# A change to a kernel

A Trainium2 kernel in raw Bass. Each change is traced through the code before it is run; then its result is given, and at the end why.

## The inputs

From the reference program:

~~~python
kernel_name = 'mk_cond_resid_d4_seqx_r8_9d43b2'
~~~

The reference program's inputs, by name, type and shape:

~~~text
x: float32 [2, 512, 128]
cond_8: float32 [2, 8]
L0_cond_skill_gate: float32 [8, 128, 512]
L0_cond_skill_up: float32 [8, 128, 512]
L0_cond_skill_down: float32 [8, 512, 128]
L0_cond_shared_gate: float32 [128, 512]
L0_cond_shared_up: float32 [128, 512]
L0_cond_shared_down: float32 [512, 128]
L1_cond_W_base: float32 [128, 128]
L1_cond_b_base: float32 [128]
L1_cond_As: float32 [8, 16, 128]
L1_cond_Bs: float32 [8, 128, 16]
L2_cond_weight: float32 [8, 128, 128]
L2_cond_mask: float32 [128, 128]
L2_cond_bias: float32 [128]
L3_cond_W_up: float32 [8, 256, 128]
L3_cond_b_up: float32 [8, 256]
L3_cond_W_gate: float32 [8, 256, 128]
L3_cond_b_gate: float32 [8, 256]
L3_cond_W_down: float32 [8, 128, 256]
L3_cond_b_down: float32 [8, 128]
~~~

## The kernel

This version passes the check below.

~~~python
import concourse.bass as bass
from concourse import mybir
from contextlib import ExitStack
def build(nc, x, cond, sk_gate, sk_up, sk_down, sh_gate, sh_up, sh_down, W_base, b_base, As, Bs,
          weight, mask, bias, W_up, b_up, W_gate, b_gate, W_down, b_down, out):
    F32, F32R, U32 = mybir.dt.float32, mybir.dt.float32r, mybir.dt.uint32
    ALU, ACT, AX = mybir.AluOpType, mybir.ActivationFunctionType, mybir.AxisListType
    B, S, D = x.shape
    E, _, I = sk_gate.shape
    R = As.shape[1]
    H = W_up.shape[1]
    P = 128
    J = S // P
    C = I // P
    HC = H // P
    TOP = 2
    LORA_SCALE = 32.0 / R
    ROUTE_SCALE = 1.0 / 12
    assert D == P and E * R == P and E == 8
    BLOCKS = [(0, 0), (0, 1)] + [(1 + TOP * b + k, b) for b in range(B) for k in range(TOP)]
    SETS = 1 + TOP * B
    STEPS = len(BLOCKS) * C
    FIRST_STEPS = (B + TOP) * C
    LAG = 2
    GATE, UP, DOWN = range(3)
    RING = 3
    WARM_BEFORE_X, WARM_AFTER_X = 5, 2
    ROUTE_STEPS = 5
    FOLDS = [P >> k for k in range(1, P.bit_length())]
    GELU_AHEAD = (1, STEPS - 1)
    EXPERT = 2
    MIX = 3
    PREP = MIX + E + 1
    PAIR = 2
    OUT_PARTS = B * J // PAIR
    X1_STEP = PREP + 9
    assert X1_STEP >= FIRST_STEPS - 1 + LAG
    ctx = ExitStack()
    with ctx:
        def sb(name, shape, dt=F32):
            return ctx.enter_context(nc.sbuf_tensor(name, shape, dt))
        def ps(name):
            return ctx.enter_context(nc.psum_tensor(name, [P, 512], F32))
        def sem(name):
            return ctx.enter_context(nc.semaphore(name))
        ident = sb("ident", [P, P])
        cond_all = sb("cond_all", [P, B, E])
        top_val = sb("top_val", [P, B, 8])
        top_idx = sb("top_idx", [P, B, 8], U32)
        neg_max = sb("neg_max", [P, B])
        top_exp = sb("top_exp", [P, B, TOP])
        exp_sum = sb("exp_sum", [P, B, 1])
        exp_inv = sb("exp_inv", [P, B, 1])
        w_norm = sb("w_norm", [P, B, TOP])
        w_stop = sb("w_stop", [P, B, TOP])
        w_route = sb("w_route", [P, B, TOP])
        x_tok = sb("x_tok", [P, B, S])
        xT_hi = sb("xT_hi", [P, B, S], F32R)
        xT_lo = sb("xT_lo", [P, B, S], F32R)
        w_raw = sb("w_raw", [P, SETS, 3, I])
        w_hi = sb("w_hi", [P, SETS, 3, I], F32R)
        w_lo = sb("w_lo", [P, SETS, 3, I], F32R)
        gelu = sb("gelu", [P, 2, S])
        hid = sb("hid", [P, RING, S])
        hid_hi = sb("hid_hi", [P, RING, S], F32R)
        hid_lo = sb("hid_lo", [P, RING, S], F32R)
        base_sb = sb("base_sb", [P, P])
        b1_col = sb("b1_col", [P, 1])
        b1_wide = sb("b1_wide", [P, P])
        as_sb = sb("as_sb", [P, P])
        bs_sb = sb("bs_sb", [P, E, R])
        bs_mix = sb("bs_mix", [P, B, E, R])
        bsT = sb("bsT", [P, B, P])
        mix_w = sb("mix_w", [P, E, P])
        mask_sb = sb("mask_sb", [P, P])
        mix_acc = sb("mix_acc", [P, B, P])
        A1T = sb("A1T", [P, B, P])
        A2 = sb("A2", [P, B, P])
        QT_hi = sb("QT_hi", [P, B, P], F32R)
        QT_lo = sb("QT_lo", [P, B, P], F32R)
        Q_sp = sb("Q_sp", [P, B, 2, P], F32R)
        cb_row = sb("cb_row", [P, B, P])
        upgate_raw = sb("upgate_raw", [P, B, 2 * HC, P])
        down_raw = sb("down_raw", [P, B, P, HC])
        bug_col = sb("bug_col", [P, B, 2, HC])
        row_bias = sb("row_bias", [P, B, 2, P])
        bias_prod = sb("bias_prod", [P, B, 2 * HC, P])
        out_bias = sb("out_bias", [P, B, P])
        upgateT_hi = sb("upgateT_hi", [P, B, 2 * HC * P], F32R)
        upgateT_lo = sb("upgateT_lo", [P, B, 2 * HC * P], F32R)
        downT_sp = sb("downT_sp", [P, B, HC, 2, P], F32R)
        R_hi = sb("R_hi", [P, B, 2 * HC * P], F32R)
        R_lo = sb("R_lo", [P, B, 2 * HC * P], F32R)
        ug_bias = sb("ug_bias", [P, B, 2 * HC])
        x1_hi = sb("x1_hi", [P, B, S], F32R)
        x1_lo = sb("x1_lo", [P, B, S], F32R)
        silu = sb("silu", [P, HC, S])
        hid3 = sb("hid3", [P, HC, S])
        hid3_hi = sb("hid3_hi", [P, B, HC, S], F32R)
        hid3_lo = sb("hid3_lo", [P, B, HC, S], F32R)
        result = gelu
        zeros = sb("zeros", [P, P], F32R)
        table_scratch = sb("table_scratch", [P, 4])
        gate_ps = [ps("gate_ps0"), ps("gate_ps1")]
        up_ps = [ps("up_ps0"), ps("up_ps1")]
        acc_ps = [ps("acc_ps0"), ps("acc_ps1")]
        work_ps = [ps("work_ps0"), ps("work_ps1")]
        cond_in = sem("cond_in")
        x_in = [sem(f"x_in{b}") for b in range(B)]
        w_in = [[sem(f"w_in{s}_{m}") for m in range(3)] for s in range(SETS)]
        l1_in, l2_in = sem("l1_in"), sem("l2_in")
        l3_in = [sem(f"l3_in{b}") for b in range(B)]
        stored = [sem(f"stored{k}") for k in range(OUT_PARTS)]
        ident_set, ident_ready = sem("ident_set"), sem("ident_ready")
        bs_mix_ready = sem("bs_mix_ready")
        base_ready, b1_wide_ready = sem("base_ready"), sem("b1_wide_ready")
        top_found, neg_max_ready, top_exp_ready = sem("top_found"), sem("neg_max_ready"), sem("top_exp_ready")
        route_step = sem("route_step")
        zeros_ready = sem("zeros_ready")
        scratch_ready, tables_loaded = sem("scratch_ready"), sem("tables_loaded")
        xT_ready, xT_hi_ready, xT_lo_ready = sem("xT_ready"), sem("xT_hi_ready"), sem("xT_lo_ready")
        w_hi_ready = [[sem(f"w_hi_ready{s}_{m}") for m in range(3)] for s in range(SETS)]
        w_lo_ready = [[sem(f"w_lo_ready{s}_{m}") for m in range(3)] for s in range(SETS)]
        gate_ready, up_ready, down_done = sem("gate_ready"), sem("up_ready"), sem("down_done")
        gelu_ready, hid_ready = sem("gelu_ready"), sem("hid_ready")
        hid_hi_ready, hid_lo_ready = sem("hid_hi_ready"), sem("hid_lo_ready")
        mix_step, masked_ready = sem("mix_step"), sem("masked_ready")
        prep_mm = sem("prep_mm")
        bsT_ready, A2_ready, A1T_ready = sem("bsT_ready"), sem("A2_ready"), sem("A1T_ready")
        QT_hi_ready, QT_lo_ready = sem("QT_hi_ready"), sem("QT_lo_ready")
        Q_hi_ready, Q_lo_ready = sem("Q_hi_ready"), sem("Q_lo_ready")
        cb_row_ready, out_bias_ready = sem("cb_row_ready"), sem("out_bias_ready")
        bias_fold = [sem(f"bias_fold{b}") for b in range(B)]
        upgateT_hi_ready, upgateT_lo_ready = sem("upgateT_hi_ready"), sem("upgateT_lo_ready")
        downT_hi_ready, downT_lo_ready = sem("downT_hi_ready"), sem("downT_lo_ready")
        R_hi_ready, R_lo_ready = sem("R_hi_ready"), sem("R_lo_ready")
        ug_bias_ready = sem("ug_bias_ready")
        x1_hi_ready, x1_lo_ready = sem("x1_hi_ready"), sem("x1_lo_ready")
        up3_ready, gate3_ready = sem("up3_ready"), sem("gate3_ready")
        silu_ready, hid3_ready = sem("silu_ready"), sem("hid3_ready")
        hid3_hi_ready, hid3_lo_ready = sem("hid3_hi_ready"), sem("hid3_lo_ready")
        out_ready, corr_ready, result_ready = sem("out_ready"), sem("corr_ready"), sem("result_ready")
        (ST_BS, ST_A, ST_Q, ST_BIAS, ST_UGT0, ST_UGT1, ST_DNT, ST_R0, ST_R1) = range(9)
        def f32(ap):
            return ap.bitcast(F32)
        def corr(k):
            return mix_w[:, k * PAIR:(k + 1) * PAIR, :]
        def step_parts(n):
            s, b = BLOCKS[n // C]
            return s, b, n % C
        def tail_banks(u, c):
            return {(0, 0): work_ps, (0, 1): (up_ps[0], gate_ps[0]),
                    (1, 0): (acc_ps[1], gate_ps[1]), (1, 1): work_ps}[u, c]
        def out_bank(u, k):
            return ((acc_ps[0], up_ps[1]), (up_ps[0], gate_ps[0]))[u][k][:, :].rearrange("p (j m d) -> p j m d", j=PAIR, m=2)
        block = ctx.enter_context(nc.Block())
        @block.sync
        def _(sp):
            def load_x(b):
                sp.dma_start(x_tok[:, b, :], x[b, :, :].rearrange("(p j) d -> p (j d)", j=J)).then_inc(x_in[b], 16)
            load_x(0)
            sp.dma_start(w_raw[:, 0, GATE, :], sh_gate).then_inc(w_in[0][GATE], 16)
            sp.dma_start(cond_all[:, :, :], cond.rearrange("b e -> (b e)").partition_broadcast(P)).then_inc(cond_in, 16)
            sp.dma_start(w_raw[:, 0, UP, :], sh_up).then_inc(w_in[0][UP], 16)
            load_x(1)
            sp.dma_start(w_raw[:, 0, DOWN, :].rearrange("p (c h) -> p c h", c=C),
                         sh_down.rearrange("(c p) h -> p c h", p=P)).then_inc(w_in[0][DOWN], 16)
            def load_expert(s, e):
                one = bass.ds(e, 1)
                for m, w in ((GATE, sk_gate), (UP, sk_up)):
                    sp.dma_start(w_raw[:, s, m, :], w[one, :, :].rearrange("e h i -> h (e i)")).then_inc(w_in[s][m], 16)
                sp.dma_start(w_raw[:, s, DOWN, :].rearrange("p (c h) -> p c h", c=C),
                             sk_down[one, :, :].rearrange("e (c p) h -> p (e c) h", p=P)).then_inc(w_in[s][DOWN], 16)
            def load_l3(b, e):
                one = bass.ds(e, 1)
                for m, w in ((0, W_up), (1, W_gate)):
                    sp.dma_start(upgate_raw[:, b, m * HC:(m + 1) * HC, :],
                                 w[one, :, :].rearrange("e (p c) d -> p (e c) d", c=HC)).then_inc(l3_in[b], 16)
                sp.dma_start(down_raw[:, b, :, :],
                             W_down[one, :, :].rearrange("e d (p c) -> d (e p) c", c=HC)).then_inc(l3_in[b], 16)
                for m, v in ((0, b_up), (1, b_gate)):
                    sp.dma_start(bug_col[:, b, m, :],
                                 v[one, :].rearrange("e (p c) -> p (e c)", c=HC)).then_inc(l3_in[b], 16)
                sp.dma_start(row_bias[:, b, 1, :],
                             b_down[one, :].rearrange("e d -> (e d)").partition_broadcast(P)).then_inc(l3_in[b], 16)
            sp.wait_ge(top_found, B)
            first = [sp.value_load(top_idx[0:1, b, 0:1], min_val=0, max_val=E - 1) for b in range(B)]
            second = [sp.value_load(top_idx[0:1, b, 1:2], min_val=0, max_val=E - 1) for b in range(B)]
            load_expert(1, first[0])
            with nc.allow_non_contiguous_dma(reason="128 single values"):
                sp.dma_start(b1_col[:, :], b_base.rearrange("(o a) -> o a", a=1)).then_inc(l1_in, 16)
            sp.dma_start(as_sb[:, :], As.rearrange("e r c -> (e r) c")).then_inc(l1_in, 16)
            sp.dma_start(bs_sb[:, :, :], Bs.rearrange("e o r -> o e r")).then_inc(l1_in, 16)
            sp.dma_start(base_sb[:, :], W_base).then_inc(l1_in, 16)
            sp.dma_start(mix_w[:, :, :], weight.rearrange("g o t -> o g t")).then_inc(l2_in, 16)
            sp.dma_start(mask_sb[:, :], mask).then_inc(l2_in, 16)
            load_expert(2, second[0])
            for b in range(B):
                sp.dma_start(row_bias[:, b, 0, :], bias.partition_broadcast(P)).then_inc(l3_in[b], 16)
                load_l3(b, first[b])
            load_expert(3, first[1])
            load_expert(4, second[1])
            for k in range(OUT_PARTS):
                u, lo = k // PAIR, k % PAIR * PAIR * D
                sp.wait_ge(result_ready, k + 1)
                sp.dma_start(out[u, :, :].rearrange("(p j) d -> p (j d)", j=J)[:, lo:lo + PAIR * D],
                             result[:, u, lo:lo + PAIR * D]).then_inc(stored[k], 16)
            for k in range(OUT_PARTS):
                sp.wait_ge(stored[k], 16)
        @block.gpsimd
        def _(pool):
            nc.gpsimd.memset(ident[:, :], 0.0).then_inc(ident_set, 1)
            pool.wait_ge(ident_set, 1)
            nc.gpsimd.affine_select(out=ident[:, :], in_=ident[:, :], compare_op=ALU.not_equal, fill=1.0, base=0,
                                    pattern=[[-1, P]], channel_multiplier=1).then_inc(ident_ready, 1)
            def split_weight(s, m):
                pool.wait_ge(w_hi_ready[s][m], 1)
                nc.gpsimd.tensor_tensor(w_lo[:, s, m, :], w_raw[:, s, m, :], f32(w_hi[:, s, m, :]),
                                        ALU.subtract).then_inc(w_lo_ready[s][m], 1)
            split_weight(0, DOWN)
            for m in range(3):
                split_weight(1, m)
            pool.wait_ge(l1_in, 16 * 4)
            pool.wait_ge(cond_in, 16)
            for b in range(B):
                nc.gpsimd.tensor_tensor(bs_mix[:, b, :, :], bs_sb[:, :, :],
                                        cond_all[:, b, :].unsqueeze(2).to_broadcast([P, E, R]),
                                        ALU.mult).then_inc(bs_mix_ready, 1)
            nc.gpsimd.tensor_tensor(base_sb[:, :], base_sb[:, :], ident[:, :], ALU.add).then_inc(base_ready, 1)
            nc.gpsimd.tensor_copy(b1_wide[:, :], b1_col[:, 0:1].to_broadcast([P, P])).then_inc(b1_wide_ready, 1)
            for m in range(3):
                split_weight(2, m)
            for s in range(3, SETS):
                for m in range(3):
                    split_weight(s, m)
            pool.wait_ge(cb_row_ready, 1)
            for b in range(B):
                pool.wait_ge(l3_in[b], 16 * 7)
                nc.gpsimd.tensor_tensor(bias_prod[:, b, :, :], upgate_raw[:, b, :, :],
                                        cb_row[:, b, :].unsqueeze(1).to_broadcast([P, 2 * HC, P]),
                                        ALU.mult).then_inc(bias_fold[b], 1)
                nc.gpsimd.tensor_tensor(out_bias[:, b, :], cb_row[:, b, :], row_bias[:, b, 1, :],
                                        ALU.add).then_inc(out_bias_ready, 1)
            for fold, half in enumerate(FOLDS):
                for b in range(B):
                    pool.wait_ge(bias_fold[b], fold + 1)
                    nc.gpsimd.tensor_tensor(bias_prod[:, b, :, 0:half], bias_prod[:, b, :, 0:half],
                                            bias_prod[:, b, :, half:2 * half], ALU.add).then_inc(bias_fold[b], 1)
            for b in range(B):
                pool.wait_ge(bias_fold[b], len(FOLDS) + 1)
                nc.gpsimd.tensor_tensor(ug_bias[:, b, :], bias_prod[:, b, :, 0], bug_col[:, b, :, :].rearrange("p m c -> p (m c)"),
                                        ALU.add).then_inc(ug_bias_ready, 1)
            pool.wait_ge(hid3_hi_ready, HC + 1)
            nc.gpsimd.tensor_tensor(hid3_lo[:, 1, 0, :], hid3[:, 0, :], f32(hid3_hi[:, 1, 0, :]),
                                    ALU.subtract).then_inc(hid3_lo_ready, 1)
        @block.scalar
        def _(act):
            def route_exp():
                act.wait_ge(neg_max_ready, 1)
                for b in range(B):
                    nc.scalar.activation(top_exp[:, b, :], top_val[:, b, 0:TOP], ACT.Exp,
                                         bias=neg_max[:, b:b + 1]).then_inc(top_exp_ready, 1)
            def split_x(b):
                act.wait_ge(xT_ready, b + 1)
                nc.scalar.activation(xT_hi[:, b, :], acc_ps[b][:, :], ACT.Copy).then_inc(xT_hi_ready, 1)
            def split_weight(s, m):
                act.wait_ge(w_in[s][m], 16)
                nc.scalar.activation(w_hi[:, s, m, :], w_raw[:, s, m, :], ACT.Copy).then_inc(w_hi_ready[s][m], 1)
            act.wait_ge(scratch_ready, 1)
            nc.scalar.activation(table_scratch[:, 1:2], table_scratch[:, 0:1], ACT.Exp).then_inc(tables_loaded, 1)
            split_x(0)
            route_exp()
            split_weight(0, UP)
            nc.scalar.activation(table_scratch[:, 2:3], table_scratch[:, 0:1], ACT.Gelu_apprx_tanh).then_inc(tables_loaded, 1)
            def prepare(n):
                k = n - EXPERT
                if 0 <= k < 3 * (SETS - 1):
                    split_weight(1 + k // 3, k % 3)
                if n == PREP + ST_BS:
                    act.wait_ge(prep_mm, ST_BS + 1)
                    nc.scalar.activation(bsT[:, :, :], work_ps[0][:, 0:B * P], ACT.Copy, scale=LORA_SCALE).then_inc(bsT_ready, 1)
            def leave_work_banks(n):
                if n == PREP + ST_Q:
                    act.wait_ge(prep_mm, ST_Q + 1)
                    nc.scalar.activation(QT_hi[:, :, :], work_ps[0][:, 0:B * P], ACT.Copy).then_inc(QT_hi_ready, 1)
                    nc.scalar.activation(Q_sp[:, :, 0, :], work_ps[0][:, B * P:2 * B * P].rearrange("p (b d) -> p b d", b=B),
                                         ACT.Copy).then_inc(Q_hi_ready, 1)
                for b in range(B):
                    if n == PREP + ST_UGT0 + b:
                        act.wait_ge(prep_mm, ST_UGT0 + b + 1)
                        nc.scalar.activation(upgateT_hi[:, b, :], work_ps[b][:, :], ACT.Copy).then_inc(upgateT_hi_ready, 1)
                if n == PREP + ST_DNT:
                    act.wait_ge(prep_mm, ST_DNT + 1)
                    nc.scalar.activation(downT_sp[:, :, :, 0, :], work_ps[0][:, :].rearrange("p (b c d) -> p b c d", b=B, c=HC),
                                         ACT.Copy).then_inc(downT_hi_ready, 1)
                for b in range(B):
                    if n == PREP + ST_R0 + b:
                        act.wait_ge(prep_mm, ST_R0 + b + 1)
                        nc.scalar.activation(R_hi[:, b, :], work_ps[1 - b][:, :], ACT.Copy).then_inc(R_hi_ready, 1)
            def split_x1(u):
                if u == 0:
                    act.wait_ge(down_done, FIRST_STEPS)
                else:
                    act.wait_ge(down_done, STEPS)
                nc.scalar.activation(x1_hi[:, u, :], acc_ps[u][:, :], ACT.Copy).then_inc(x1_hi_ready, 1)
            def tail_silu(u, c):
                act.wait_ge(up3_ready, HC * u + c + 1)
                if (u, c) == (0, 0):
                    act.wait_ge(ug_bias_ready, B)
                if u:
                    act.wait_ge(hid3_ready, c + 1)
                nc.scalar.activation(silu[:, c, :], tail_banks(u, c)[0][:, :], ACT.Silu,
                                     bias=ug_bias[:, u, c:c + 1]).then_inc(silu_ready, 1)
            def tail_hid_hi(u, c):
                act.wait_ge(hid3_ready, HC * u + c + 1)
                nc.scalar.activation(hid3_hi[:, u, c, :], hid3[:, c, :], ACT.Copy).then_inc(hid3_hi_ready, 1)
            def gelu_gate(n):
                act.wait_ge(gate_ready, n + 1)
                if n >= 2:
                    act.wait_ge(hid_ready, n - 1)
                nc.scalar.activation(gelu[:, n % 2, :], gate_ps[n % 2][:, :], ACT.Gelu_apprx_tanh).then_inc(gelu_ready, 1)
            def hid_high(n):
                act.wait_ge(hid_ready, n + 1)
                if n >= RING:
                    act.wait_ge(down_done, n - RING + 1)
                nc.scalar.activation(hid_hi[:, n % RING, :], hid[:, n % RING, :], ACT.Copy).then_inc(hid_hi_ready, 1)
            for n in range(STEPS):
                if n not in GELU_AHEAD:
                    gelu_gate(n)
                if n == 0:
                    split_x(1)
                prepare(n)
                if n + 1 in GELU_AHEAD:
                    gelu_gate(n + 1)
                if n < STEPS - 1:
                    hid_high(n)
                leave_work_banks(n)
                if n == X1_STEP:
                    split_x1(0)
            act.wait_ge(ug_bias_ready, B)
            nc.scalar.activation(table_scratch[:, 3:4], ug_bias[:, 0, 0:1], ACT.Silu).then_inc(tables_loaded, 1)
            tail_silu(0, 0)
            split_x1(1)
            tail_silu(0, 1)
            tail_hid_hi(0, 1)
            tail_silu(1, 0)
            tail_silu(1, 1)
            tail_hid_hi(1, 1)
        @block.vector
        def _(dve):
            nc.vector.memset(zeros[:, :].bitcast(F32), 0.0).then_inc(zeros_ready, 1)
            nc.vector.memset(table_scratch[:, 0:1], 0.0).then_inc(scratch_ready, 1)
            def route_weights(step):
                if step == 0:
                    dve.wait_ge(top_exp_ready, B)
                    op = nc.vector.tensor_tensor(exp_sum[:, :, :], top_exp[:, :, 0:1], top_exp[:, :, 1:2], ALU.add)
                else:
                    dve.wait_ge(route_step, B + step)
                if step == 1:
                    op = nc.vector.reciprocal(exp_inv[:, :, :], exp_sum[:, :, :])
                if step == 2:
                    op = nc.vector.tensor_tensor(w_norm[:, :, :], top_exp[:, :, :], exp_inv[:, :, :].to_broadcast([P, B, TOP]), ALU.mult)
                if step == 3:
                    op = nc.vector.tensor_scalar(w_stop[:, :, :], w_norm[:, :, :], 1.0 - ROUTE_SCALE, None, ALU.mult)
                if step == 4:
                    op = nc.vector.scalar_tensor_tensor(w_route[:, :, :], w_norm[:, :, :], ROUTE_SCALE, w_stop[:, :, :],
                                                        ALU.mult, ALU.add)
                op.then_inc(route_step, 1)
            def split_x(b):
                dve.wait_ge(xT_hi_ready, b + 1)
                nc.vector.tensor_tensor(xT_lo[:, b, :], acc_ps[b][:, :], f32(xT_hi[:, b, :]),
                                        ALU.subtract).then_inc(xT_lo_ready, 1)
            def split_shared(m, lo, hi):
                dve.wait_ge(w_hi_ready[0][m], 1 if lo == 0 or m != GATE else 2)
                nc.vector.tensor_tensor(w_lo[:, 0, m, lo:hi], w_raw[:, 0, m, lo:hi], f32(w_hi[:, 0, m, lo:hi]),
                                        ALU.subtract).then_inc(w_lo_ready[0][m], 1)
            dve.wait_ge(w_in[0][GATE], 16)
            nc.vector.tensor_copy(w_hi[:, 0, GATE, 0:P], w_raw[:, 0, GATE, 0:P]).then_inc(w_hi_ready[0][GATE], 1)
            split_shared(GATE, 0, P)
            dve.wait_ge(cond_in, 16)
            for b in range(B):
                nc.vector.max(top_val[:, b, :], cond_all[:, b, :]).then_inc(route_step, 1)
            dve.wait_ge(route_step, B)
            for b in range(B):
                nc.vector.max_index(top_idx[:, b, :], top_val[:, b, :], cond_all[:, b, :]).then_inc(top_found, 1)
            nc.vector.tensor_scalar(neg_max[:, :], top_val[:, :, 0], -1.0, None, ALU.mult).then_inc(neg_max_ready, 1)
            split_x(0)
            split_shared(UP, 0, P)
            nc.vector.tensor_copy(w_hi[:, 0, GATE, P:I], w_raw[:, 0, GATE, P:I]).then_inc(w_hi_ready[0][GATE], 1)
            split_shared(GATE, P, I)
            split_shared(UP, P, I)
            dve.wait_ge(w_in[0][DOWN], 16)
            nc.vector.tensor_copy(w_hi[:, 0, DOWN, :], w_raw[:, 0, DOWN, :]).then_inc(w_hi_ready[0][DOWN], 1)
            def mix(g):
                for b in range(B):
                    y = cond_all[:, b, g:g + 1]
                    if g == 0:
                        dve.wait_ge(l2_in, 16 * 2)
                        op = nc.vector.tensor_scalar(mix_acc[:, b, :], mix_w[:, g, :], y, None, ALU.mult)
                    else:
                        dve.wait_ge(mix_step, B * (g - 1) + b + 1)
                        op = nc.vector.scalar_tensor_tensor(mix_acc[:, b, :], mix_w[:, g, :], y, mix_acc[:, b, :],
                                                            ALU.mult, ALU.add)
                    op.then_inc(mix_step, 1)
            def prepare(n):
                if 1 <= n <= ROUTE_STEPS:
                    route_weights(n - 1)
                if MIX <= n < MIX + E:
                    mix(n - MIX)
                if n == MIX + E:
                    dve.wait_ge(mix_step, B * E)
                    nc.vector.tensor_tensor(mix_acc[:, :, :], mix_acc[:, :, :],
                                            mask_sb[:, :].unsqueeze(1).to_broadcast([P, B, P]),
                                            ALU.mult).then_inc(masked_ready, 1)
            def leave_work_banks(n):
                if n == PREP + ST_A:
                    dve.wait_ge(prep_mm, ST_A + 1)
                    nc.vector.tensor_tensor(A2[:, :, :], work_ps[0][:, B * P:2 * B * P].rearrange("p (b o) -> p b o", b=B),
                                            ident[:, :].unsqueeze(1).to_broadcast([P, B, P]),
                                            ALU.add).then_inc(A2_ready, 1)
                    dve.wait_ge(base_ready, 1)
                    nc.vector.tensor_tensor(A1T[:, :, :], work_ps[1][:, 0:B * P].rearrange("p (b c) -> p b c", b=B),
                                            base_sb[:, :].unsqueeze(1).to_broadcast([P, B, P]),
                                            ALU.add).then_inc(A1T_ready, 1)
                if n == PREP + ST_Q:
                    dve.wait_ge(Q_hi_ready, 1)
                    nc.vector.tensor_tensor(Q_sp[:, :, 1, :], work_ps[0][:, B * P:2 * B * P].rearrange("p (b d) -> p b d", b=B),
                                            f32(Q_sp[:, :, 0, :]), ALU.subtract).then_inc(Q_lo_ready, 1)
                if n == PREP + ST_BIAS:
                    dve.wait_ge(QT_hi_ready, 1)
                    nc.vector.tensor_tensor(QT_lo[:, :, :], work_ps[0][:, 0:B * P].rearrange("p (b d) -> p b d", b=B),
                                            f32(QT_hi[:, :, :]), ALU.subtract).then_inc(QT_lo_ready, 1)
                    dve.wait_ge(prep_mm, ST_BIAS + 1)
                    dve.wait_ge(l3_in[0], 16 * 7)
                    nc.vector.tensor_tensor(cb_row[:, :, :], work_ps[1][:, 0:B * P].rearrange("p (b d) -> p b d", b=B),
                                            row_bias[:, 0:1, 0, :].to_broadcast([P, B, P]), ALU.add).then_inc(cb_row_ready, 1)
                for b in range(B):
                    if n == PREP + ST_UGT0 + b:
                        dve.wait_ge(upgateT_hi_ready, b + 1)
                        nc.vector.tensor_tensor(upgateT_lo[:, b, :], work_ps[b][:, :], f32(upgateT_hi[:, b, :]),
                                                ALU.subtract).then_inc(upgateT_lo_ready, 1)
                if n == PREP + ST_DNT:
                    dve.wait_ge(downT_hi_ready, 1)
                    for b in range(B):
                        nc.vector.tensor_tensor(downT_sp[:, b, :, 1, :],
                                                work_ps[0][:, b * HC * P:(b + 1) * HC * P].rearrange("p (c d) -> p c d", c=HC),
                                                f32(downT_sp[:, b, :, 0, :]), ALU.subtract).then_inc(downT_lo_ready, 1)
                for b in range(B):
                    if n == PREP + ST_R0 + b:
                        dve.wait_ge(R_hi_ready, b + 1)
                        nc.vector.tensor_tensor(R_lo[:, b, :], work_ps[1 - b][:, :], f32(R_hi[:, b, :]),
                                                ALU.subtract).then_inc(R_lo_ready, 1)
            def hid_high(n):
                dve.wait_ge(hid_ready, n + 1)
                dve.wait_ge(hid_hi_ready, n)
                if n >= RING:
                    dve.wait_ge(down_done, n - RING + 1)
                nc.vector.tensor_copy(hid_hi[:, n % RING, :], hid[:, n % RING, :]).then_inc(hid_hi_ready, 1)
            def hid_low(n):
                dve.wait_ge(hid_hi_ready, n + 1)
                if n >= RING:
                    dve.wait_ge(down_done, n - RING + 1)
                nc.vector.tensor_tensor(hid_lo[:, n % RING, :], hid[:, n % RING, :], f32(hid_hi[:, n % RING, :]),
                                        ALU.subtract).then_inc(hid_lo_ready, 1)
            def split_x1(u):
                dve.wait_ge(x1_hi_ready, u + 1)
                nc.vector.tensor_tensor(x1_lo[:, u, :], acc_ps[u][:, :], f32(x1_hi[:, u, :]),
                                        ALU.subtract).then_inc(x1_lo_ready, 1)
            def tail_hid(u, c):
                dve.wait_ge(gate3_ready, HC * u + c + 1)
                dve.wait_ge(silu_ready, HC * u + c + 1)
                if u:
                    dve.wait_ge(hid3_lo_ready, c + 1)
                nc.vector.scalar_tensor_tensor(hid3[:, c, :], tail_banks(u, c)[1][:, :],
                                               ug_bias[:, u, HC + c:HC + c + 1], silu[:, c, :],
                                               ALU.add, ALU.mult).then_inc(hid3_ready, 1)
            def tail_hid_hi(u, c):
                dve.wait_ge(hid3_ready, HC * u + c + 1)
                nc.vector.tensor_copy(hid3_hi[:, u, c, :], hid3[:, c, :]).then_inc(hid3_hi_ready, 1)
            def tail_hid_lo(u, c):
                dve.wait_ge(hid3_hi_ready, HC * u + c + 1)
                if (u, c) == (1, 1):
                    dve.wait_ge(hid3_lo_ready, HC + 1)
                nc.vector.tensor_tensor(hid3_lo[:, u, c, :], hid3[:, c, :], f32(hid3_hi[:, u, c, :]),
                                        ALU.subtract).then_inc(hid3_lo_ready, 1)
            def tail_low_order(k):
                dve.wait_ge(out_ready, k + 1)
                if k == 0:
                    dve.wait_ge(out_bias_ready, B)
                u = k // PAIR
                nc.vector.tensor_tensor(corr(k), out_bank(u, k % PAIR)[:, :, 1, :],
                                        out_bias[:, u, :].unsqueeze(1).to_broadcast([P, PAIR, D]),
                                        ALU.add).then_inc(corr_ready, 1)
            def tail_result(k):
                dve.wait_ge(corr_ready, k + 1)
                u, cols = k // PAIR, slice(k % PAIR * PAIR * D, (k % PAIR + 1) * PAIR * D)
                nc.vector.tensor_tensor(result[:, u, cols].rearrange("p (j d) -> p j d", d=D),
                                        out_bank(u, k % PAIR)[:, :, 0, :], corr(k),
                                        ALU.add).then_inc(result_ready, 1)
            def hidden(n):
                s, b, c = step_parts(n)
                dve.wait_ge(gelu_ready, n + 1)
                dve.wait_ge(up_ready, n + 1)
                if s == 0:
                    op = nc.vector.tensor_tensor(hid[:, n % RING, :], up_ps[n % 2][:, :], gelu[:, n % 2, :], ALU.mult)
                else:
                    k = (s - 1) % TOP
                    if n == B * C:
                        dve.wait_ge(route_step, B + ROUTE_STEPS)
                    op = nc.vector.scalar_tensor_tensor(hid[:, n % RING, :], up_ps[n % 2][:, :], w_route[:, b, k:k + 1],
                                                        gelu[:, n % 2, :], ALU.mult, ALU.mult)
                op.then_inc(hid_ready, 1)
            for n in range(STEPS):
                hidden(n)
                if n == 0:
                    split_x(1)
                if n == STEPS - 1:
                    hid_high(n)
                if n < PREP + ST_Q:
                    leave_work_banks(n)
                if n:
                    hid_low(n - 1)
                prepare(n)
                if n >= PREP + ST_Q:
                    leave_work_banks(n)
                if n == X1_STEP:
                    split_x1(0)
            hid_low(STEPS - 1)
            tail_hid(0, 0)
            tail_hid_hi(0, 0)
            tail_hid_lo(0, 0)
            split_x1(1)
            tail_hid(0, 1)
            tail_hid_lo(0, 1)
            tail_hid(1, 0)
            tail_hid_hi(1, 0)
            tail_hid(1, 1)
            tail_low_order(0)
            tail_low_order(1)
            tail_hid_lo(1, 1)
            tail_result(0)
            tail_result(1)
            tail_low_order(2)
            tail_low_order(3)
            tail_result(2)
            tail_result(3)
        @block.tensor
        def _(pe):
            def product(dst, w_pair, v_pair, start, stop):
                nc.tensor.matmul(dst, w_pair[0], v_pair[0], start=start, stop=False)
                nc.tensor.matmul(dst, w_pair[1], v_pair[0], start=False, stop=False)
                return nc.tensor.matmul(dst, w_pair[0], v_pair[1], start=False, stop=stop)
            def turn_x(b):
                pe.wait_ge(x_in[b], 16)
                for j in range(J):
                    last = nc.tensor.matmul(acc_ps[b][:, j * P:(j + 1) * P], x_tok[:, b, j * P:(j + 1) * P], ident[:, :],
                                            is_transpose=True, start=j == 0, stop=j == J - 1)
                last.then_inc(xT_ready, 1)
            def hidden(n):
                s, b, c = step_parts(n)
                xT = (xT_hi[:, b, :], xT_lo[:, b, :])
                cols = slice(c * P, (c + 1) * P)
                for m, banks, read, done in ((GATE, gate_ps, gelu_ready, gate_ready), (UP, up_ps, hid_ready, up_ready)):
                    dst, w = banks[n % 2][:, :], (w_hi[:, s, m, cols], w_lo[:, s, m, cols])
                    parts = 1 if s or c == 0 else 2
                    if n >= 2:
                        pe.wait_ge(read, n - 1)
                    if c < 2:
                        pe.wait_ge(w_hi_ready[s][m], parts if m == GATE else 1)
                    nc.tensor.matmul(dst, w[0], xT[0], start=True, stop=False)
                    if c < 2:
                        pe.wait_ge(w_lo_ready[s][m], parts)
                    nc.tensor.matmul(dst, w[1], xT[0], start=False, stop=False)
                    if c == 0 and s == 0:
                        pe.wait_ge(xT_lo_ready, b + 1)
                    nc.tensor.matmul(dst, w[0], xT[1], start=False, stop=True).then_inc(done, 1)
            def down(n):
                s, b, c = step_parts(n)
                cols = slice(c * P, (c + 1) * P)
                if c == 0:
                    pe.wait_ge(w_hi_ready[s][DOWN], 1)
                    pe.wait_ge(w_lo_ready[s][DOWN], 1)
                if n in (0, C):
                    pe.wait_ge(xT_lo_ready, b + 1)
                closes = n + 1 in (FIRST_STEPS, STEPS)
                w_h, w_l = w_hi[:, s, DOWN, cols], w_lo[:, s, DOWN, cols]
                pe.wait_ge(hid_hi_ready, n + 1)
                nc.tensor.matmul(acc_ps[b][:, :], w_h, hid_hi[:, n % RING, :], start=False, stop=False,
                                 skip_group_check=True)
                nc.tensor.matmul(acc_ps[b][:, :], w_l, hid_hi[:, n % RING, :], start=False, stop=False,
                                 skip_group_check=True)
                pe.wait_ge(hid_lo_ready, n + 1)
                nc.tensor.matmul(acc_ps[b][:, :], w_h, hid_lo[:, n % RING, :], start=False,
                                 stop=closes, skip_group_check=True).then_inc(down_done, 1)
            def prepare(n):
                if n == PREP + ST_BS:
                    pe.wait_ge(l1_in, 16 * 4)
                    pe.wait_ge(bs_mix_ready, B)
                    for b in range(B):
                        last = nc.tensor.transpose(work_ps[0][:, b * P:(b + 1) * P],
                                                   bs_mix[:, b, :, :].rearrange("o e r -> o (e r)"), ident[:, :])
                    last.then_inc(prep_mm, 1)
                if n == PREP + ST_A:
                    pe.wait_ge(bsT_ready, 1)
                    for b in range(B):
                        nc.tensor.matmul(work_ps[1][:, b * P:(b + 1) * P], bsT[:, b, :], as_sb[:, :], start=True, stop=True)
                    pe.wait_ge(masked_ready, 1)
                    for b in range(B):
                        last = nc.tensor.transpose(work_ps[0][:, (B + b) * P:(B + b + 1) * P], mix_acc[:, b, :], ident[:, :])
                    last.then_inc(prep_mm, 1)
                if n == PREP + ST_Q:
                    pe.wait_ge(A2_ready, 1)
                    pe.wait_ge(A1T_ready, 1)
                    for b in range(B):
                        nc.tensor.matmul(work_ps[0][:, b * P:(b + 1) * P], A2[:, b, :], A1T[:, b, :], start=True, stop=True)
                    for b in range(B):
                        last = nc.tensor.matmul(work_ps[0][:, (B + b) * P:(B + b + 1) * P], A1T[:, b, :], A2[:, b, :],
                                                start=True, stop=True)
                    last.then_inc(prep_mm, 1)
                if n == PREP + ST_BIAS:
                    pe.wait_ge(b1_wide_ready, 1)
                    nc.tensor.matmul(work_ps[1][:, 0:B * P], b1_wide[:, :], A2[:, :, :].rearrange("p b d -> p (b d)"),
                                     start=True, stop=True).then_inc(prep_mm, 1)
                if n in (PREP + ST_UGT0, PREP + ST_UGT1):
                    b = n - PREP - ST_UGT0
                    pe.wait_ge(l3_in[b], 16 * 7)
                    if b == 0:
                        pe.wait_ge(QT_lo_ready, 1)
                        pe.wait_ge(Q_lo_ready, 1)
                    else:
                        pe.wait_ge(cb_row_ready, 1)
                    for k in range(2 * HC):
                        last = nc.tensor.transpose(work_ps[b][:, k * P:(k + 1) * P], upgate_raw[:, b, k, :], ident[:, :])
                    last.then_inc(prep_mm, 1)
                if n == PREP + ST_DNT:
                    pe.wait_ge(upgateT_lo_ready, 1)
                    for b in range(B):
                        for c in range(HC):
                            k = b * HC + c
                            last = nc.tensor.transpose(work_ps[0][:, k * P:(k + 1) * P], down_raw[:, b, :, c], ident[:, :])
                    last.then_inc(prep_mm, 1)
                if n in (PREP + ST_R0, PREP + ST_R1):
                    b = n - PREP - ST_R0
                    pe.wait_ge(upgateT_lo_ready, B)
                    if b == 1:
                        pe.wait_ge(downT_lo_ready, B)
                    product(work_ps[1 - b][:, :], (QT_hi[:, b, :], QT_lo[:, b, :]), (upgateT_hi[:, b, :], upgateT_lo[:, b, :]),
                            True, True).then_inc(prep_mm, 1)
            def tail_up_gate(u, c):
                up, gate = tail_banks(u, c)
                x1 = (x1_hi[:, u, :], x1_lo[:, u, :])
                if c == 0:
                    pe.wait_ge(x1_hi_ready, u + 1)
                    pe.wait_ge(x1_lo_ready, u + 1)
                if (u, c) == (0, 0):
                    pe.wait_ge(R_lo_ready, B)
                if (u, c) == (0, 1):
                    pe.wait_ge(gelu_ready, STEPS - 1)
                    pe.wait_ge(hid_ready, STEPS - 1)
                if (u, c) == (1, 0):
                    pe.wait_ge(gelu_ready, STEPS)
                if (u, c) == (1, 1):
                    pe.wait_ge(hid3_ready, 1)
                for dst, k, done in ((up, c, up3_ready), (gate, HC + c, gate3_ready)):
                    cols = slice(k * P, (k + 1) * P)
                    product(dst[:, :], (R_hi[:, u, cols], R_lo[:, u, cols]), x1, True, True).then_inc(done, 1)
            def out_tiles(u, v_hi, v_lo, w_sp, start, stop, ready=None):
                for j in range(J):
                    k, first, last = j // PAIR, j % PAIR == 0, j % PAIR == PAIR - 1
                    tile, cols = out_bank(u, k)[:, j % PAIR, :, :], slice(j * P, (j + 1) * P)
                    nc.tensor.matmul(tile, v_hi[:, cols], w_sp, start=start and first, stop=False)
                    mm = nc.tensor.matmul(tile[:, 1, :], v_lo[:, cols], w_sp[:, 0, :], start=False, stop=stop and last)
                    if ready and last:
                        mm.then_inc(ready, 1)
            def tail_residual(u):
                if u == 0:
                    pe.wait_ge(Q_lo_ready, 1)
                    pe.wait_ge(x1_lo_ready, 1)
                    pe.wait_ge(hid_ready, STEPS)
                else:
                    pe.wait_ge(hid3_ready, 2)
                out_tiles(u, x1_hi[:, u, :], x1_lo[:, u, :], Q_sp[:, u, :, :], True, False)
            def tail_down(u, c):
                pe.wait_ge(hid3_hi_ready, HC * u + c + 1)
                pe.wait_ge(hid3_lo_ready, HC * u + c + 1)
                if (u, c) == (0, 0):
                    pe.wait_ge(downT_lo_ready, B)
                end = c == HC - 1
                out_tiles(u, hid3_hi[:, u, c, :], hid3_lo[:, u, c, :], downT_sp[:, u, c, :, :], False, end,
                          out_ready if end else None)
            def warm_up(count):
                for _ in range(count):
                    nc.tensor.matmul(gate_ps[1][:, :].rearrange("p (j d) -> p j d", j=J), zeros[:, :],
                                     zeros[:, :].unsqueeze(1).to_broadcast([P, J, P]), start=True, stop=True)
            pe.wait_ge(zeros_ready, 1)
            warm_up(WARM_BEFORE_X)
            pe.wait_ge(ident_ready, 1)
            turn_x(0)
            warm_up(WARM_AFTER_X)
            pe.wait_ge(xT_hi_ready, 1)
            for n in range(STEPS):
                hidden(n)
                if n == 0:
                    turn_x(1)
                if n >= LAG:
                    down(n - LAG)
                prepare(n)
            tail_up_gate(0, 0)
            tail_residual(0)
            down(STEPS - 2)
            down(STEPS - 1)
            tail_up_gate(0, 1)
            tail_down(0, 0)
            tail_up_gate(1, 0)
            tail_up_gate(1, 1)
            tail_down(0, 1)
            tail_residual(1)
            tail_down(1, 0)
            tail_down(1, 1)
_INS = ['x', 'cond_8', 'L0_cond_skill_gate', 'L0_cond_skill_up', 'L0_cond_skill_down', 'L0_cond_shared_gate',
        'L0_cond_shared_up', 'L0_cond_shared_down', 'L1_cond_W_base', 'L1_cond_b_base', 'L1_cond_As', 'L1_cond_Bs',
        'L2_cond_weight', 'L2_cond_mask', 'L2_cond_bias', 'L3_cond_W_up', 'L3_cond_b_up', 'L3_cond_W_gate',
        'L3_cond_b_gate', 'L3_cond_W_down', 'L3_cond_b_down']
def kernel(**inputs):
    import numpy as _np
    import concourse.bacc as _bacc
    from concourse import mybir as _mybir
    from concourse.bass_utils import run_bass_kernel_spmd as _run
    nc = _bacc.Bacc("TRN2", target_bir_lowering=False, num_devices=1)
    arrays, args = {}, []
    for name in _INS:
        a = _np.ascontiguousarray(inputs[name])
        arrays[f"in_{name}_dram"] = a
        args.append(nc.dram_tensor(f"in_{name}_dram", a.shape, _mybir.dt.from_np(a.dtype), kind="ExternalInput").ap())
    out = nc.dram_tensor("out_0_dram", inputs["x"].shape, _mybir.dt.from_np(_np.dtype("float32")), kind="ExternalOutput").ap()
    build(nc, *args, out)
    r = _run(nc, [arrays], core_ids=[0])
    return r.results[0]["out_0_dram"]
~~~

## The check

Each version is built for the chip and then run in the instruction-level simulator with its race detector on. The run must end, and the outputs must be finite and agree with the reference within bounds. A version can fail by a data race, a semaphore race, a deadlock, NaN or inf, wrong values, a read of memory that it has not written, or a refusal by the build. The simulator fills memory that was never written with NaN and refuses most reads of bytes that still belong to an earlier tile. The race detector takes semaphore waits and drains, with what follows from them, as order. Queue order serves between TensorE's matmuls and transposes, except in the row-tile case below; on another engine it does not order a compute instruction's write after an earlier compute instruction's read, whatever the distance. It also counts as data races, when nothing orders them, two engines on one PSUM bank and 32-partition quadrant, reads included; two matmuls from different row tiles of one tiling mode into one bank and quadrant; and two Pool instructions in which different Q7 cores both read or both write the same 16 partitions, the cores being counted from each operand's start partition. A wait on an engine's compute instruction covers its earlier compute instructions. Most reads of SBUF or PSUM bytes last written under another tensor's name are refused, padding included.

## Change 1, to the kernel above

~~~diff
--- before.py
+++ after.py
@@ -27,13 +27,12 @@
     WARM_BEFORE_X, WARM_AFTER_X = 5, 2
     ROUTE_STEPS = 5
     FOLDS = [P >> k for k in range(1, P.bit_length())]
-    GELU_AHEAD = (1, STEPS - 1)
     EXPERT = 2
     MIX = 3
     PREP = MIX + E + 1
     PAIR = 2
     OUT_PARTS = B * J // PAIR
-    X1_STEP = PREP + 9
+    X1_STEP = PREP + 10
     assert X1_STEP >= FIRST_STEPS - 1 + LAG
     ctx = ExitStack()
     with ctx:
@@ -273,12 +272,12 @@
             split_weight(0, UP)
             nc.scalar.activation(table_scratch[:, 2:3], table_scratch[:, 0:1], ACT.Gelu_apprx_tanh).then_inc(tables_loaded, 1)
             def prepare(n):
+                if n == PREP + ST_BS:
+                    act.wait_ge(prep_mm, ST_BS + 1)
+                    nc.scalar.activation(bsT[:, :, :], work_ps[0][:, 0:B * P], ACT.Copy, scale=LORA_SCALE).then_inc(bsT_ready, 1)
                 k = n - EXPERT
                 if 0 <= k < 3 * (SETS - 1):
                     split_weight(1 + k // 3, k % 3)
-                if n == PREP + ST_BS:
-                    act.wait_ge(prep_mm, ST_BS + 1)
-                    nc.scalar.activation(bsT[:, :, :], work_ps[0][:, 0:B * P], ACT.Copy, scale=LORA_SCALE).then_inc(bsT_ready, 1)
             def leave_work_banks(n):
                 if n == PREP + ST_Q:
                     act.wait_ge(prep_mm, ST_Q + 1)
@@ -325,16 +324,13 @@
                     act.wait_ge(down_done, n - RING + 1)
                 nc.scalar.activation(hid_hi[:, n % RING, :], hid[:, n % RING, :], ACT.Copy).then_inc(hid_hi_ready, 1)
             for n in range(STEPS):
-                if n not in GELU_AHEAD:
-                    gelu_gate(n)
+                gelu_gate(n)
                 if n == 0:
                     split_x(1)
+                if n:
+                    hid_high(n - 1)
+                    leave_work_banks(n - 1)
                 prepare(n)
-                if n + 1 in GELU_AHEAD:
-                    gelu_gate(n + 1)
-                if n < STEPS - 1:
-                    hid_high(n)
-                leave_work_banks(n)
                 if n == X1_STEP:
                     split_x1(0)
             act.wait_ge(ug_bias_ready, B)
@@ -423,13 +419,13 @@
                                             base_sb[:, :].unsqueeze(1).to_broadcast([P, B, P]),
                                             ALU.add).then_inc(A1T_ready, 1)
                 if n == PREP + ST_Q:
+                    dve.wait_ge(QT_hi_ready, 1)
+                    nc.vector.tensor_tensor(QT_lo[:, :, :], work_ps[0][:, 0:B * P].rearrange("p (b d) -> p b d", b=B),
+                                            f32(QT_hi[:, :, :]), ALU.subtract).then_inc(QT_lo_ready, 1)
                     dve.wait_ge(Q_hi_ready, 1)
                     nc.vector.tensor_tensor(Q_sp[:, :, 1, :], work_ps[0][:, B * P:2 * B * P].rearrange("p (b d) -> p b d", b=B),
                                             f32(Q_sp[:, :, 0, :]), ALU.subtract).then_inc(Q_lo_ready, 1)
                 if n == PREP + ST_BIAS:
-                    dve.wait_ge(QT_hi_ready, 1)
-                    nc.vector.tensor_tensor(QT_lo[:, :, :], work_ps[0][:, 0:B * P].rearrange("p (b d) -> p b d", b=B),
-                                            f32(QT_hi[:, :, :]), ALU.subtract).then_inc(QT_lo_ready, 1)
                     dve.wait_ge(prep_mm, ST_BIAS + 1)
                     dve.wait_ge(l3_in[0], 16 * 7)
                     nc.vector.tensor_tensor(cb_row[:, :, :], work_ps[1][:, 0:B * P].rearrange("p (b d) -> p b d", b=B),
@@ -516,13 +512,13 @@
                     split_x(1)
                 if n == STEPS - 1:
                     hid_high(n)
-                if n < PREP + ST_Q:
+                if n == PREP + ST_A:
                     leave_work_banks(n)
                 if n:
                     hid_low(n - 1)
                 prepare(n)
-                if n >= PREP + ST_Q:
-                    leave_work_banks(n)
+                if n > PREP + ST_Q:
+                    leave_work_banks(n - 1)
                 if n == X1_STEP:
                     split_x1(0)
             hid_low(STEPS - 1)
~~~

### Trace

1. The diff in order.
 - Constants: `GELU_AHEAD` is dropped; `X1_STEP` goes from `PREP + 9` to `PREP + 10`.
 - ACT `prepare`: the `bsT` copy out of `work_ps[0]` moves ahead of `split_weight`.
 - ACT loop: `gelu_gate(n)` runs on every trip, then `hid_high(n - 1)` and `leave_work_banks(n - 1)`, then `prepare(n)`. This touches `hid_hi`, `gelu` and the `work_ps` banks.
 - DVE `leave_work_banks`: the `QT_lo` subtraction moves from stage ST_BIAS to ST_Q, placed before the `Q_sp[..., 1, :]` subtraction. Both read `work_ps[0]`.
 - DVE loop: ST_A is handled at its own n, and every stage from ST_Q on is handled one trip later, with `leave_work_banks(n - 1)`.

2. The numbers. One bank holds S = 512 columns, so J = 4; D = 128 and B = 2. PREP = 3 + 8 + 1 = 12. STEPS = 6C has to pass ST_R1 at n = 20, and the old assertion 21 >= 4C + 1 has to hold. Both give C = 4, so STEPS = 24 and FIRST_STEPS = 16. The new `X1_STEP` is 22, and 22 >= 17. HC = 2. The stages sit at n = 12 (BS), 13 (A), 14 (Q), 15 (BIAS), 16 and 17 (UGT), 18 (DNT), 19 and 20 (R).

3. Does any `hid_high` get lost? ACT runs `hid_high(n - 1)` for n = 1..23, which is 0..22. DVE runs `hid_high(23)` after `dve.wait_ge(hid_hi_ready, n)` with n = 23, and ACT meets that in its trip 23. All 24 are present, and the increments stay ordered.

4. Can the new ACT order form a cycle?
 - Trip 1: `gelu_gate(1)` needs `gate_ready` 2. PE `hidden(1)` has no buffer wait (n < 2). ACT's earlier `split_x(1)` needs `turn_x(1)`, issued after PE `hidden(0)`. No cycle.
 - Trip 12: ACT does `gelu_gate(12)` and `hid_high(11)`, then waits for `prep_mm` 1. PE reaches `prepare(12)` after `down(10)`, which needs `hid_hi_ready` 11 and `hid_lo_ready` 11. Those come from trip 11 on both engines. `bs_mix` needs Pool past `split_weight(1, m)`, whose ACT halves ran in trips 2 to 4.
 - Trip 23: `gelu_gate(23)` needs `hid_ready` 22. `hid_high(22)` needs `hid_ready` 23 and `down_done` 20. DVE `hidden(22)` and PE `down(19)`, at PE trip 21, supply them.
 No cycle appears.

5. Is the ring of three `hid` slots still protected? DVE `hidden(n)` overwrites what `hid_high(n - 3)` and `hid_low(n - 3)` read. It waits on `gelu_ready` n + 1, and `gelu_gate(n)` follows ACT trip n - 1, which contains `hid_high(n - 2)`; so the earlier ACT read is covered. For `hid_low(n - 3)`, `up_ready` n + 1 comes from PE after `down(n - 3)`, which waited for `hid_lo_ready` n - 2. At n = 3 that is `down(0)` with `hid_lo_ready` 1. The slots are safe. `gelu` slots are held by `act.wait_ge(hid_ready, n - 1)`, which is unchanged.

6. Does the `bsT` move matter? It only precedes `split_weight(4, UP)` (n = 12, k = 10). That weight is first needed at n = 20. ST_A at PE trip 13 waits for `bsT_ready`, and DVE's `leave_work_banks(13)` comes before `hid_low(12)`, which PE `prepare(13)` does not need: its `down(11)` needs `hid_lo_ready` 12, from DVE trip 12. Closed.

7. ST_Q on ACT, now in trip 15. After `prep_mm` 3 the engine issues two reads of one bank:
 - `QT_hi` from `work_ps[0][:, 0:B * P]`, incrementing `QT_hi_ready`;
 - `Q_sp[:, :, 0, :]` from `work_ps[0][:, B * P:2 * B * P]`, incrementing `Q_hi_ready`.
 `work_ps[0]` is [128, 512] fp32, 2 KiB per partition, so columns 0..255 and 256..511 share a bank and all four quadrants.

8. ST_Q on DVE, trip 15: `dve.wait_ge(QT_hi_ready, 1)`, then the subtraction reading `work_ps[0][:, 0:B * P]`, and only then `dve.wait_ge(Q_hi_ready, 1)`. Is the second ACT read finished when the first DVE read begins? `QT_hi_ready` reaches 1 on completion of ACT's first activation, which says nothing about the following one. Earlier DVE waits in this trip are `gelu_ready` 16 and `up_ready` 16 in `hidden(15)`, and `hid_hi_ready` 15 in `hid_low(14)`. All of them come from ACT or PE work issued before these two activations. ACT's second activation has no wait on DVE. Nothing orders ACT reading columns 256..511 against DVE reading columns 0..255 of that bank.

9. Does read against read count? The Trainium skill's PSUM page says that ScalarE and VectorE on one bank and quadrant collide, reads against reads included and at disjoint columns too. The check names the same pair as a data race. In the old order DVE waited for `Q_hi_ready` first, and that covered both ACT reads before either subtraction. The moved block now runs ahead of that wait.

10. The remaining stages. ST_BIAS: PE writes `work_ps[1]` after `A1T_ready` (waited for at ST_Q), and DVE reads it for `cb_row` at trip 16. UGT0 waits for `QT_lo_ready` and `Q_lo_ready` before overwriting `work_ps[0]`; UGT1 waits for `cb_row_ready`. DNT waits for `upgateT_lo_ready` 1, R0 for 2, R1 for `downT_lo_ready` 2. From UGT0 on, each DVE reader follows its single ACT reader through the matching `_hi_ready`. The `split_x1(0)` pair at n = 22 reads `acc_ps[0]` after `down_done` 16, with the DVE half behind `x1_hi_ready`. These hold.

11. Weighing. The loop shift itself is consistent, without deadlock or lost work. The values would be right too, since both subtractions read settled data. One unordered pair remains: ACT's `Q_sp` high copy and DVE's `QT_lo` subtraction, both in `work_ps[0]`. It exists on every schedule because no semaphore separates the two. The forecast is a data race reported as a PSUM bank conflict.

Verdict before the run: it fails with a data race (chance of passing: 4 in 100).

### Result

The version failed with a data race.

~~~text
PsumBankConflict: PSUM bank conflict (core 0): DVE READ(work_ps0) and the earlier Activation READ(work_ps0) both use PSUM bank 6, partitions 0-31, and nothing orders them: the earlier instruction is Activation instruction #53 and engine DVE is only synchronized with Activation instructions through #52.
Prior Instruction I-389 : ACT Activation out=[dt.float32r@Q_sp_set:[[512, 128], [256, 2], [1, 128]]] in=[dt.float32@work_ps0_set+256:[[512, 128], [1, 256]], 0, 1, 0] func=ActivationFunctionType.Copy  update:S[Q_hi_ready]++1
Current Instruction I-637 : DVE TensorTensor wait:S[QT_hi_ready]>=1 out=[dt.float32r@QT_lo_set:[[256, 128], [1, 256]]] in=[dt.float32@work_ps0_set:[[512, 128], [1, 256]], dt.float32@QT_hi_set:[[256, 128], [1, 256]]] op=AluOpType.subtract  update:S[QT_lo_ready]++1
~~~

## Trying a fix

Steps 7 and 8 found this: Activation instruction #53 is the `Q_sp` high copy, while `QT_hi_ready` carries DVE only through #52, before the `QT_lo` read of `work_ps0`, bank 6. The repair needs `Q_hi_ready` awaited ahead of both subtractions; the DVE wait is the place, since ACT's increments are right.

~~~diff
--- before.py
+++ after.py
@@ -421,7 +421,7 @@
                 if n == PREP + ST_Q:
                     dve.wait_ge(QT_hi_ready, 1)
+                    dve.wait_ge(Q_hi_ready, 1)
                     nc.vector.tensor_tensor(QT_lo[:, :, :], work_ps[0][:, 0:B * P].rearrange("p (b d) -> p b d", b=B),
                                             f32(QT_hi[:, :, :]), ALU.subtract).then_inc(QT_lo_ready, 1)
-                    dve.wait_ge(Q_hi_ready, 1)
                     nc.vector.tensor_tensor(Q_sp[:, :, 1, :], work_ps[0][:, B * P:2 * B * P].rearrange("p (b d) -> p b d", b=B),
                                             f32(Q_sp[:, :, 0, :]), ALU.subtract).then_inc(Q_lo_ready, 1)
~~~

Both ACT reads of `work_ps[0]` now end before either DVE read, and PE overwrites the bank only after `QT_lo_ready` and `Q_lo_ready`. The moved wait adds no cycle: ACT issues both copies back to back after `prep_mm` 3 and waits for nothing from DVE between them. Later stages have one ACT reader each, followed through their own semaphores. What remains is a second fault hidden behind the first in the shifted loop, which seems unlikely. Chance of passing: 93 in 100.

The patched version passed the check.

The pass confirms that awaiting both ACT copies before the first subtraction closes the conflict, and shows no second fault; the patched version was not run on a chip. It is a cure, and the moved `QT_lo` subtraction and shifted loop stay. It gives up only the overlap with the `Q_sp` high copy, which the bank rule forbids. Issuing ACT's `QT_hi` copy after the `Q_sp` copy would also serve, so the try's "needs" is too strong. Its "one ACT reader each" is also wrong for ST_BIAS: ACT does not read that stage's result in `work_ps[1]`.

## Why change 1 failed

The rule is in the check's text and on the Trainium skill's PSUM page: two engines on one bank and quadrant conflict when nothing orders them, reads included. Before the change, DVE met `dve.wait_ge(Q_hi_ready, 1)` at ST_Q and took `QT_lo` only a stage later, so both ACT reads were behind it.

On a chip. The failing version is exposed too: the PSUM page measured ScalarE reads against VectorE reads raising `PSUM_COLLISION` and mostly returning wrong data when they overlap. This kernel on a chip: not run.

The trace in hindsight. The forecast was right; steps 8 and 9 decided it.

Steps 2, 8 and 11 hold false statements, and one list is incomplete. Step 2's "Both give C = 4" is too strong: 6C past 20 and 21 >= 4C + 1 admit C = 5 as well; the conflict does not depend on C. Step 8's list of earlier DVE waits leaves out `down_done` 12 in `hid_low(14)`, which comes from PE's `down(11)` and does not reach the second activation either. Its "issued before these two activations" is not assured for `up_ready` 16: the UP matmuls of PE's `hidden(15)` follow the GATE ones, and of `hidden(15)` ACT waits only for the GATE ones, through `gate_ready` 16. They do not wait for the second activation, so the conclusion stands. Step 11's "The values would be right too" is false for a chip: the PSUM page says colliding readers mostly get wrong data.

The first result left the later stages of step 10 untested, since the run stopped at the conflict. The patched version ran through them and passed, which bears out steps 4 and 10 on the shifted loop.

To carry over. When a change moves a PSUM read to another stage or ahead of a wait, check that every access another engine makes to that bank and quadrant is ordered either before the read, by a wait in front of it, or after it, and not just the access that produced its operand.
